# A change to a kernel

A Trainium2 kernel in raw Bass. Each change is traced through the code before it is run; then its result is given, and at the end why.

## The inputs

The reference program's inputs, by name, type and shape:

~~~text
x: float32 [4, 512, 128]
ctx_1024: float32 [4, 77, 128]
L0_xattn_Wq: float32 [128, 128]
L0_xattn_bq: float32 [128]
L0_xattn_Wk: float32 [128, 128]
L0_xattn_bk: float32 [128]
L0_xattn_Wv: float32 [128, 128]
L0_xattn_bv: float32 [128]
L0_xattn_Wo: float32 [128, 128]
L0_xattn_bo: float32 [128]
L0_ffn_w_router: float32 [8, 128]
L0_ffn_Wg: float32 [8, 256, 128]
L0_ffn_Wu: float32 [8, 256, 128]
L0_ffn_Wd: float32 [8, 128, 256]
L0_ffn_sg: float32 [256, 128]
L0_ffn_su: float32 [256, 128]
L0_ffn_sd: float32 [128, 256]
L1_attn_W_qkv: float32 [384, 128]
L1_xattn_ln_media_w: float32 [128]
L1_xattn_ln_media_b: float32 [128]
L1_xattn_ln_lat_w: float32 [128]
L1_xattn_ln_lat_b: float32 [128]
L1_xattn_Wq: float32 [128, 1024]
L1_xattn_bq: float32 [1024]
L1_xattn_Wkv: float32 [128, 2048]
L1_xattn_bkv: float32 [2048]
L1_xattn_Wout: float32 [1024, 128]
L1_xattn_bout: float32 [128]
L1_ffn_cn_w1: float32 [128, 128]
L1_ffn_cn_b1: float32 [128]
L1_ffn_cn_w2: float32 [128, 64]
L1_ffn_cn_b2: float32 [64]
L1_ffn_cn_w3: float32 [64, 32]
L1_ffn_cn_b3: float32 [32]
L1_ffn_cn_w4: float32 [32, 1]
L1_ffn_cn_b4: float32 [1]
L1_ffn_gc_w1: float32 [128, 64]
L1_ffn_gc_b1: float32 [64]
L1_ffn_gc_w2: float32 [64, 32]
L1_ffn_gc_b2: float32 [32]
L1_ffn_gc_w3: float32 [32, 1]
L1_ffn_gc_b3: float32 [1]
L1_ffn_adaptive_range: float32 [1]
~~~

## The kernel

This version passes the check below. Parts that the changes do not touch are left out, as marked.

~~~python
from contextlib import ExitStack
import concourse.bass as bass
from concourse import mybir
F32 = mybir.dt.float32
F32R = mybir.dt.float32r
U32 = mybir.dt.uint32
ACT = mybir.ActivationFunctionType
ALU = mybir.AluOpType
AX = mybir.AxisListType
P = 128
B, S, D = 4, 512, 128
NT = S // P
TILES = B * NT
CK = 77
NH = 16
DH = D // NH
DW = 64
INNER = NH * DW
NHP = NH // 2
PAIRS = B * NHP
KEYS = S + CK
KEYS_PAD = KEYS + 1
KB = (KEYS + P - 1) // P
E, HID = 8, 256
EXPERTS = E + 1
HB = HID // P
CYCLES = 3
LN_EPS = 1e-5
COS_EPS = 1e-8
L2_EPS = 1e-12
KSUM_EPS = 1e-6
LN_SCALE = 65536.0
SCALE_N = DH ** -0.5
SCALE_W = DW ** -0.5
D_NORMS = [("D", 0), ("D", 1), ("lat", 0), ("D", 2), ("lat", 1), ("D", 3), ("lat", 2), ("lat", 3)]
LN_KEYS = ([("A", b) for b in range(B)] + [("media", 0)] + [("B", b) for b in range(B)]
           + [("C", b) for b in range(B)] + D_NORMS
           + [("E", b) for b in range(B)] + [("F", b) for b in range(B)])
LN = {key: n for n, key in enumerate(LN_KEYS)}
# ... lines 40 to 57 left out
LAST_ROUTER = 3
BIAS_ROW = 5
# ... lines 60 to 64 left out
        for kind, b in between0(tt):
# ... lines 66 to 80 left out
        for kind, b in between0(tt):
# ... lines 82 to 97 left out
LA, LV = lane_a_tasks(), lane_v_tasks()
SLOTS = 2 * KB
STEPS = PAIRS
MAX_UNITS = {0: [0], 1: [1, 2], 2: [3, 4], 3: [5], 4: [6, 7], 5: [8, 9]}
# ... lines 102 to 107 left out
    b, hp = divmod(p, NHP)
# ... lines 109 to 116 left out
def splits(tasks, slot):
    now = [(key, 0) for key in tasks.get(slot, []) if key[0] in ("Q", "K", "Kt")]
    return ([(key, 1) for key in tasks.get(slot - 1, []) if key[0] in ("Q", "K")] + now
            + [(key, 1) for key, _ in now if key[0] == "Kt"])
PROLOGUE = ([("Q", 0), ("K", 0), ("Kt", 0), ("V", 0, 0), ("V", 0, 1), ("max", 0), ("max", 1), ("V", 0, 2), ("max", 2),
             ("max", 3), ("V", 0, 3), ("max", 4), ("max", 5), ("V", 0, 4), ("max", 6), ("max", 7), ("V", 0, 5), ("max", 8),
             ("max", 9), ("c", 0), ("Q", 1), ("V", 0, 6), ("K", 1), ("V", 0, 7), ("Kt", 1), ("V", 0, 8), ("V", 0, 9)])
EPILOGUE = [("oT", PAIRS - 1), ("yE", B - 1)]
def proj_tasks():
    t = [key for key in PROLOGUE if key[0] != "max"]
    for p in range(STEPS):
        for slot in range(SLOTS):
            t += step_tasks(p).get(slot, [])
    return {key: n for n, key in enumerate(t + EPILOGUE)}
PJ = proj_tasks()
def decoder(nc, x, ctx, wq0, bq0, wk0, bk0, wv0, bv0, wo0, bo0, w_router, w_g, w_u, w_d, s_g, s_u, s_d, w_qkv,
            med_w, med_b, lat_w, lat_b, wq1, bq1, wkv1, bkv1, wout1, bout1,
            cw1, cb1_, cw2, cb2_, cw3, cb3_, cw4, cb4_, gw1, gb1, gw2, gb2, gw3, gb3, arange, out):
    es = ExitStack()
    with es:
        def sb(name, shape, dt=F32):
            return es.enter_context(nc.sbuf_tensor(name, shape, dt))
        def sem(name):
            return es.enter_context(nc.semaphore(name))
        X_EVEN, X_ODD = sb("X_EVEN", [P, TILES, D]), sb("X_ODD", [P, TILES, D])
        XS = {"0": X_EVEN, "A": X_ODD, "B": X_EVEN, "C": X_ODD, "D": X_EVEN, "E": X_ODD}
        xt_at = nc.sbuf_base
        XT = sb("XT", [P, B, S])
        Y = sb("Y", [P, B, NT, D])
        BIG = sb("BIG", [P, 6656])
        reg_at = nc.sbuf_base
        REG = sb("REG", [P, 6400])
        st = sb("st", [P, 2, NT, 6])
        mv = sb("mv", [P, len(LN), NT, 2])
        ve = sb("ve", [P, len(LN), NT])
        rs = sb("rs", [P, len(LN), NT])
        ident = sb("ident", [P, P])
        ones = sb("ones", [P, P])
        half_neg = sb("half_neg", [P, NT])
# ... lines 156 to 161 left out
        wq0s, wk0s, wv0s, wo0s = (sb(n, [P, P]) for n in ("wq0s", "wk0s", "wv0s", "wo0s"))
        b0s = sb("b0s", [P, 3])
        bo0s = sb("bo0s", [P, D])
        wqkvT = sb("wqkvT", [P, 3, P])
        wrT = sb("wrT", [P, E])
        lnw = sb("lnw", [P, 4])
        wq1s = sb("wq1s", [P, INNER])
        wout1s = sb("wout1s", [P, INNER // P, D])
        b1s = sb("b1s", [P, 3, INNER // P])
        bout1s = sb("bout1s", [P, D])
        CB0, CB1 = bo0s, bout1s
        bv0b = sb("bv0b", [P, P])
        cn1, cn2, cn3, cn4 = (sb(n, [P, P]) for n in ("cn1", "cn2", "cn3", "cn4"))
# ... lines 175 to 194 left out
        kse = sb("kse", [P, B])
        gsum = sb("gsum", [P, B])
        gact1, gact2 = sb("gact1", [64, B]), sb("gact2", [32, B])
        gth = sb("gth", [P, B])
        cA, cB = sb("cA", [P, 1]), sb("cB", [P, B])
        cbias = sb("cbias", [P, 2])
        MEDT = sb("MEDT", [P, B, KEYS_PAD - S])
        QA = [[sb(f"QA{r}{h}", [P, S], F32R) for h in range(2)] for r in range(3)]
        KA = [[sb(f"KA{r}{h}", [P, KEYS_PAD], F32R) for h in range(2)] for r in range(3)]
        QB = [[sb(f"QB{r}{h}", [P, S], F32R) for h in range(2)] for r in range(3)]
        KBt = [[sb(f"KB{r}{h}", [P, KEYS_PAD], F32R) for h in range(2)] for r in range(3)]
        mxm = sb("mxm", [P, 2, 2, NT])
        mxt = sb("mxt", [P, 2, 2, NT])
# ... lines 208 to 211 left out
        VXA = sb("VXA", [P, 2, KB, NH, DW + 1])
        NW = HB * EXPERTS * D
        vflat = VXA[:].rearrange("p a j h d -> p (a j h d)")
        up_weights = vflat[:, 0:2 * NW].rearrange("p (a k d) -> p a k d", a=2, d=P)
        wgT, wuT, wdT = (vflat[:, NW * n:NW * n + NW].rearrange("p (k d) -> p k d", d=P) for n in range(3))
        def over(name, at, shape):
            return nc.alloc_sbuf_tensor_at(name, shape, F32R, offset=at)
        UPHI = over("UPHI", reg_at, [P, 2, EXPERTS * HB, P])
        UPLO = over("UPLO", vxa_at, [P, 2, EXPERTS * HB, P])
        XHI = over("XHI", reg_at + 4 * (6400 - 2 * S), [P, 2, S])
        XLO = over("XLO", xt_at, [P, B, S])
        DG = Y[:].rearrange("p b t d -> p b (t d)")
        RBv = BIG[:, 0:2048].rearrange("p (b n) -> p b n", b=B)
        EX = BIG[:, 2048:6144].rearrange("p (r t n) -> p r t n", r=2, t=NT)
        GX = REG[:, 0:1024].rearrange("p (r n) -> p r n", r=2)
        SM = BIG[:, 0:2 * NH * CK].rearrange("p (r n) -> p r n", r=2)
        PT0 = BIG[0:CK, 2560:2560 + 2 * NH * P].rearrange("p (r h n) -> p r h n", r=2, h=NH)
        QT0 = vflat[:, 3 * NW:3 * NW + 2048].rearrange("p (b n) -> p b n", b=B)
        ctxT, k0T = (vflat[:, 3 * NW + n:3 * NW + n + B * CK].rearrange("p (b k) -> p b k", b=B) for n in (2048, 2048 + B * CK))
        ctxn = vflat[0:CK, 3 * NW + 2048 + 2 * B * CK:3 * NW + 2048 + 2 * B * CK + B * D].rearrange("p (b d) -> p b d", b=B)
        KBD = REG[:, 0:B * NH * CK].rearrange("p (b h k) -> p b h k", b=B, h=NH)
        bv1b = BIG[:, 5120:5120 + NHP * P].rearrange("p (c n) -> p c n", c=NHP)
        C0, C0T = Y, XT
        SG = BIG[:, 0:2048].rearrange("p (r n) -> p r n", r=4)
        HX = BIG[:, 2048:5120].rearrange("p (r k n) -> p r k n", r=3, k=HB)
        QK = BIG[:, 0:4096].rearrange("p (b t n) -> p b t n", b=B, t=NT)
        VXv = REG[:, 2048:2048 + B * NT * (D + 1)].rearrange("p (b t n) -> p b t n", b=B, t=NT)
        KVB = BIG[:, 4096:4096 + B * (D + NH)].rearrange("p (b n) -> p b n", b=B)
        SSQ = BIG[:, 4672:4672 + B * 128].rearrange("p (b n) -> p b n", b=B)
        SQ = REG[:, 0:1024].rearrange("p (r t n) -> p r t n", r=2, t=2)
        QTD = XT
        LAT, LATT = Y, XT
        PX = BIG[:, 0:2048].rearrange("p (r n) -> p r n", r=4)
        CT = BIG[:, 2048:2048 + 2 * NT * P].rearrange("p (r t n) -> p r t n", r=2, t=NT)
        OT = REG[:, 0:NHP * S].rearrange("p (c n) -> p c n", c=NHP)
        wkv1s = REG[:, 6400 - 2 * INNER:6400]
        FS = XT
# ... lines 249 to 251 left out
        TH = REG[:, 0:2048].rearrange("p (b n) -> p b n", b=B)
        CP = REG[:, 2048:4096].rearrange("p (b n) -> p b n", b=B)
        PS = es.enter_context(nc.psum_tensor("PS", [P, 8, 512], F32))
        def bank_a(n):
            return PS[:, 4 + n % 2, :]
        def bank_v(n):
            return PS[:, 6 + n % 2, :]
        x_in = [sem(f"x_in{b}") for b in range(B)]
        ctx_in, w0_in, moe_in, qkv_in, perc_in, cn_in, wkv_in = (sem(n) for n in ("ctx_in", "w0_in", "moe_in", "qkv_in", "perc_in", "cn_in", "wkv_in"))
        consts = sem("consts")
        a_full, a_free, v_full, v_free = (sem(n) for n in ("a_full", "a_free", "v_full", "v_free"))
        var_ready, rstd_ready, x_ready = sem("var_ready"), sem("rstd_ready"), sem("x_ready")
        dve_seq, act_seq = sem("dve_seq"), sem("act_seq")
        sq_ready, ss_ready, rn_ready, diag_ready = (sem(n) for n in ("sq_ready", "ss_ready", "rn_ready", "diag_ready"))
        dots_ready, sim_ready, exp_ready = sem("dots_ready"), sem("sim_ready"), sem("exp_ready")
        xr_ready = sem("xr_ready")
        uphi_ready, uplo_ready, xhi_ready, xlo_ready = (sem(n) for n in ("uphi_ready", "uplo_ready", "xhi_ready", "xlo_ready"))
        kbd_ready, kbd_more, bv1_ready, bvb_ready = (sem(n) for n in ("kbd_ready", "kbd_more", "bv1_ready", "bvb_ready"))
        s0_ready, s0_sub, p0_ready, pv0_full, pv0_free = (sem(n) for n in ("s0_ready", "s0_sub", "p0_ready", "pv0_full", "pv0_free"))
        dl_ready, th_ready = sem("dl_ready"), sem("th_ready")
        g_ready, u_ready, silu_ready, h_ready = (sem(n) for n in ("g_ready", "u_ready", "silu_ready", "h_ready"))
        qkv_ready, qk_copied, vx_ready, sqq_ready, ssq_ready, lnorm_ready, qkn_ready, kvb_ready = (
            sem(n) for n in ("qkv_ready", "qk_copied", "vx_ready", "sqq_ready", "ssq_ready", "lnorm_ready", "qkn_ready", "kvb_ready"))
        pj_full, pj_free, hi_ready, lo_ready = (sem(n) for n in ("pj_full", "pj_free", "hi_ready", "lo_ready"))
        mu_full, mu_free, cm_ready = (sem(n) for n in ("mu_full", "mu_free", "cm_ready"))
        c_in = [sem(f"c_in{r}") for r in range(3)]
        sw_ready, pw_ready, pv_ready, on_ready = (sem(n) for n in ("sw_ready", "pw_ready", "pv_ready", "on_ready"))
        gs_ready, coef_ready, state_ready, out_sem = (sem(n) for n in ("gs_ready", "coef_ready", "state_ready", "out_sem"))
        block = es.enter_context(nc.Block())
        N_W0, N_MOE, N_QKV, N_PERC, N_CN = 16 * 8, 16 * 6, 16 * 2, 16 * 10, 16 * 15
        N_CONST = 19
        N_POOL = 22
        N_E_OPERANDS = 20
        def xtile(k, b):
            return XS[k][:, NT * b:NT * b + NT, :]
        @block.sync
        def _(sp):
# ... lines 289 to 291 left out
            for dst, src in ((wq0s, wq0), (wk0s, wk0), (wv0s, wv0), (wo0s, wo0)):
                sp.dma_start(dst[:], src).then_inc(w0_in, 16)
            for n, src in enumerate((bq0, bk0, bv0)):
                sp.dma_start(b0s[:, n:n + 1], src.rearrange("(p a) -> p a", a=1)).then_inc(w0_in, 16)
# ... lines 296 to 303 left out
            for n, src in enumerate((med_w, med_b, lat_w, lat_b)):
                sp.dma_start(lnw[:, n:n + 1], src.rearrange("(p a) -> p a", a=1)).then_inc(perc_in, 16)
            sp.dma_start(wq1s[:], wq1).then_inc(perc_in, 16)
            sp.dma_start(wout1s[:], wout1).then_inc(perc_in, 16)
            sp.dma_start(b1s[:, 0, :], bq1).then_inc(perc_in, 16)
# ... lines 309 to 337 left out
        def _(pool):
# ... lines 339 to 362 left out
            def settled(ins):
                setup[0] += 1
                ins.then_inc(bvb_ready, 1)
                pool.wait_ge(bvb_ready, setup[0])
            def last_layers():
                pool.wait_ge(cn_in, N_CN)
                settled(pool.tensor_copy(cn4[0:32, :], w4col[:, 0:1].broadcast_to([32, P])))
                settled(pool.tensor_copy(gn3[:], w4col[:, 1:2].broadcast_to([32, P])))
            def rstd(key):
                n = LN[key]
                rows = CK if key[0] == "media" else P
                pool.wait_ge(var_ready, n + 1)
                pool.tensor_tensor(rs[0:rows, n, :], ve[0:rows, n, :], half_neg[0:rows, 0:NT], ALU.pow).then_inc(rstd_ready, 1)
# ... lines 376 to 391 left out
            rstd(("media", 0))
            pool.wait_ge(v_free, LV["k0",] + 1)
            for b in range(1, B):
                pool.tensor_tensor(KBD[:, b], k0T[:, b, :].unsqueeze(1).broadcast_to([P, NH, CK]),
                                   hmask[:].unsqueeze(2).broadcast_to([P, NH, CK]), ALU.mult).then_inc(kbd_more, 1)
            pool.wait_ge(v_free, LV["cb0",] + 1)
            def residual0(b):
                pool.wait_ge(a_full, LA["xT", "B", b] + 1)
                pool.tensor_tensor(xtile("A", b), xtile("A", b), CB0[:].unsqueeze(1).broadcast_to([P, NT, D]), ALU.add).then_inc(xr_ready, 1)
            for b in range(B - 1):
                residual0(b)
            def split_x(b):
                pool.wait_ge(xhi_ready, b + 1)
                pool.wait_ge(v_full, LV["router", b] + 1)
                pool.tensor_tensor(XLO[:, b, :], XT[:, b, :], XHI[:, b % 2, :].bitcast(F32), ALU.subtract).then_inc(xlo_ready, 1)
            def split_w(e):
                pool.wait_ge(uphi_ready, e + 1)
                blocks = slice(HB * e, HB * e + HB)
                pool.tensor_tensor(UPLO[:, :, blocks, :], up_weights[:, :, blocks, :], UPHI[:, :, blocks, :].bitcast(F32),
                                   ALU.subtract).then_inc(uplo_ready, 1)
            rstd(("B", 0))
            residual0(B - 1)
            split_x(0)
            rstd(("B", 1))
            split_x(1)
            rstd(("B", 2))
            for e in range(EXPERTS):
                split_w(e)
                if e == 2:
                    rstd(("B", 3))
            for b in range(B):
                rstd(("C", b))
                if b < 2:
                    split_x(b + 2)
            pool.wait_ge(v_full, LV["down", B - 1, E] + 1)
            settled(pool.memset(VXA[:, :, :, :, DW:DW + 1], 1.0))
            for key in D_NORMS:
                rstd(key)
            pool.wait_ge(v_free, LV["cb1",] + 1)
            for b in range(B):
                pool.wait_ge(x_ready, LN["lat", b] + 1)
                pool.tensor_tensor(xtile("D", b), xtile("D", b), CB1[:].unsqueeze(1).broadcast_to([P, NT, D]), ALU.add).then_inc(xr_ready, 1)
            last_layers()
            for p in range(STEPS):
                if p % NHP == 1 and p > 1:
# ... lines 437 to 441 left out
        def _(act):
            def evac(key, dst, rows=P, cols=512, func=ACT.Copy, shape=None, **kw):
                n = LA[key]
                act.wait_ge(a_full, n + 1)
                src = bank_a(n)[0:rows, 0:cols]
                if shape:
                    src = src.rearrange(shape[0], **shape[1])
                act.activation(dst, src, func, **kw).then_inc(a_free, 1)
            act.wait_ge(consts, N_CONST)
            for b in range(B):
# ... lines 452 to 466 left out
            def input0(b):
                evac(("xT", "B", b), XT[:, b, :])
            def queries0(b):
                evac(("qT0", b), QT0[:, b, :], func=ACT.Identity, bias=b0s[:, 0:1])
            def exp0(tt):
                act.wait_ge(s0_sub, tt + 1)
                act.activation(SM[:, tt % 2, :], SM[:, tt % 2, :], ACT.Exp, scale=SCALE_N).then_inc(p0_ready, 1)
            def exp_top(b):
                act.wait_ge(dl_ready, b + 1)
                act.activation(th0[:, b, :], dl[:, b, :], ACT.Exp).then_inc(th_ready, 1)
            input0(0)
            def split_x(b):
                act.wait_ge(a_free, LA["xT", "C", b] + 1)
                if b >= 2:
                    act.wait_ge(u_ready, HB * EXPERTS * (b - 1))
                act.activation(XHI[:, b % 2, :], XT[:, b, :], ACT.Copy).then_inc(xhi_ready, 1)
            queries0(0)
            exp0(0)
            for tt in range(TILES):
# ... lines 486 to 491 left out
                for kind, b in between0(tt):
# ... lines 493 to 496 left out
                    elif kind == "q":
                        queries0(b)
                    elif kind == "media":
                        act.wait_ge(perc_in, N_PERC)
                        evac(("mediaT",), MEDT[:, :, 0:CK], cols=B * CK, shape=("p (b k) -> p b k", {"k": CK}),
                             func=ACT.Identity, scale=lnw[:, 0:1], bias=lnw[:, 1:2])
                    elif kind == "xC":
                        evac(("xT", "C", b), XT[:, b, :])
                        split_x(b)
                for kind, b in between0(tt - 1):
                    if kind == "route":
                        exp_top(b)
            act.wait_ge(moe_in, N_MOE)
            act.wait_ge(s0_ready, TILES)
            for e in range(EXPERTS):
                blocks = slice(HB * e, HB * e + HB)
                act.activation(UPHI[:, :, blocks, :], up_weights[:, :, blocks, :], ACT.Copy).then_inc(uphi_ready, 1)
                if e == 1:
                    evac(("xT", "C", B - 2), XT[:, B - 2, :])
                    evac(("cT", B - 1), C0T[:, B - 1, :])
            for n in range(B * EXPERTS * HB):
                act.wait_ge(g_ready, n + 1)
                if n >= 4:
                    act.wait_ge(h_ready, n - 3)
                act.activation(SG[:, n % 4, :], PS[:, n % 2, :], ACT.Silu).then_inc(silu_ready, 1)
                if n == HB:
                    exp_top(B - 2)
                if n == HB * EXPERTS:
                    split_x(2)
                if n == 2 * HB * EXPERTS:
                    split_x(3)
                if n == HB * (LAST_ROUTER + 2) - 1:
                    evac(("xT", "C", B - 1), XT[:, B - 1, :])
                    exp_top(B - 1)
            for b in range(B):
                evac(("xT", "D", b), XT[:, b, :])
            act.wait_ge(h_ready, B * EXPERTS * HB)
            act.wait_ge(v_full, LV["down", B - 1, E] + 1)
            for b in range(B):
                for t in range(NT):
                    act.wait_ge(qkv_ready, NT * b + t + 1)
                    act.activation(QK[:, b, t, :], PS[:, t, 0:2 * D], ACT.Copy).then_inc(qk_copied, 1)
                act.wait_ge(qk_copied, NT * (b + 1))
                if b >= 1:
# ... lines 541 to 544 left out
            for b in range(B):
                act.wait_ge(ssq_ready, b + 1)
                act.activation(SSQ[:, b], SSQ[:, b], ACT.Ln, scale=LN_SCALE).then_inc(act_seq, 1)
            for b in range(B):
                act.wait_ge(act_seq, b + 1)
                act.activation(SSQ[:, b], SSQ[:, b], ACT.Exp, scale=-0.5, bias=lnb[:]).then_inc(lnorm_ready, 1)
            for b in range(B):
                act.wait_ge(qkn_ready, b + 1)
                qk = QK[:, b].rearrange("p t n -> p (t n)")
                act.activation(qk, qk, ACT.Exp).then_inc(act_seq, 1)
            for b in range(B):
                act.wait_ge(act_seq, B + b + 1)
                qk = QK[:, b].rearrange("p t n -> p (t n)")
                act.activation(qk, qk, ACT.Ln, bias=ones[:, 0:1]).then_inc(act_seq, 1)
            for b in range(B):
                evac(("qT", b), QTD[:, b, :])
            for b in range(B):
                evac(("latT", b), LATT[:, b, :], func=ACT.Identity, scale=lnw[:, 2:3], bias=lnw[:, 3:4])
            act.activation(MEDT[:, :, CK:CK + 1], MEDT[:, :, CK - 1:CK], ACT.Copy).then_inc(act_seq, 1)
            def hi(key, h):
                kind, p = key
                r, hp = p % 3, p % NHP
                n = PJ[key]
                own, other = slice(DW * h, DW * h + DW), slice(DW * (1 - h), DW * (1 - h) + DW)
                act.wait_ge(pj_full, n + 1)
                if p >= 3 and kind == "Q" and h == 0:
                    act.wait_ge(sw_ready, SLOTS * (p - 2))
                if kind == "Q":
                    dsts, width, bias = (QA[r][h][own, :], QB[r][h][own, :]), S, b1s[own, 0, hp:hp + 1]
                elif kind == "K":
                    dsts, width, bias = (KA[r][h][own, 0:S], KA[r][h][other, 0:S]), S, b1s[own, 1, hp:hp + 1]
                else:
                    dsts, width, bias = (KA[r][h][own, S:KEYS_PAD], KA[r][h][other, S:KEYS_PAD]), KEYS_PAD - S, b1s[own, 1, hp:hp + 1]
                for dst in dsts:
                    act.activation(dst, PS[own, 6 + n % 2, 0:width], ACT.Identity, bias=bias).then_inc(hi_ready, 1)
            act.wait_ge(a_full, LA["latT", B - 1] + 1)
            for p in range(2):
                for kind in ("Q", "K", "Kt"):
# ... lines 583 to 614 left out
        def _(dve):
            count = [0]
            def link(ins):
                count[0] += 1
                ins.then_inc(dve_seq, 1)
                dve.wait_ge(dve_seq, count[0])
            def norm_stats(key, src, rows=P):
                n = LN[key]
                for t in range(NT):
                    ins = dve.bn_stats(out=st[0:rows, n % 2, t, :], in_=src[0:rows, t, :])
                link(ins)
                for t in range(NT):
                    ins = dve.bn_aggr(out=mv[0:rows, n, t, :], in_=st[0:rows, n % 2, t, :])
                link(ins)
                dve.tensor_scalar_add(ve[0:rows, n, :], mv[0:rows, n, :, 1], LN_EPS).then_inc(var_ready, 1)
            def norm_apply(key, src, dst, rows=P):
                n = LN[key]
                dve.wait_ge(rstd_ready, n + 1)
                for t in range(NT):
                    ins = dve.tensor_scalar(dst[0:rows, t, :], src[0:rows, t, :], mv[0:rows, n, t, 0:1], rs[0:rows, n, t:t + 1],
                                            ALU.subtract, ALU.mult)
                ins.then_inc(x_ready, 1)
            def norm(key, src, dst, rows=P):
                norm_stats(key, src, rows)
                norm_apply(key, src, dst, rows)
# ... lines 640 to 650 left out
            def sims(b):
                for j in range(NT):
                    n = NT * b + j
                    dve.wait_ge(a_free, LA["rb", b] + 1)
                    link(dve.tensor_scalar(GX[:, n % 2, :], RBv[:, b, :], rn[:, n:n + 1], 1.0 / COS_EPS, ALU.mult, ALU.min))
                    dve.wait_ge(dots_ready, n + 1)
                    dve.wait_ge(sq_ready, TILES)
                    if b >= 2:
                        dve.wait_ge(v_full, LV["oA", b - 2] + 1)
                    dve.tensor_tensor(EX[:, b % 2, j, :], PS[:, j, :], GX[:, n % 2, :], ALU.mult).then_inc(sim_ready, 1)
# ... lines 661 to 715 left out
            def y_b(b):
                n = LV["yB", b]
                dve.wait_ge(v_full, n + 1)
                dve.wait_ge(xr_ready, b + 1)
                dve.tensor_tensor(Y[:, b], bank_v(n).rearrange("p (t d) -> p t d", t=NT), xtile("A", b), ALU.add).then_inc(v_free, 1)
                dve.wait_ge(v_free, n + 1)
                norm_stats(("B", b), Y[:, b])
            def divide0(tt):
                b, t = divmod(tt, NT)
                dve.wait_ge(pv0_full, tt + 1)
                o = PS[:, 3, 0:NH * (DH + 1)].rearrange("p (h d) -> p h d", h=NH)
                link(dve.reciprocal(r0[:, tt % 2, :], o[:, :, DH]))
                dve.tensor_tensor(C0[:, b, t, :].rearrange("p (h d) -> p h d", h=NH), o[:, :, 0:DH],
                                  r0[:, tt % 2, :].unsqueeze(2).broadcast_to([P, NH, DH]), ALU.mult).then_inc(pv0_free, 1)
# ... lines 730 to 768 left out
                    norm_apply(("B", tt // NT - 1), Y[:, tt // NT - 1], xtile("B", tt // NT - 1))
# ... lines 770 to 778 left out
            def gate(n):
                e_all, k = divmod(n, HB)
                dve.wait_ge(silu_ready, n + 1)
                dve.wait_ge(u_ready, n + 1)
                if e_all >= 3:
                    dve.wait_ge(v_full, LV["down", (e_all - 3) // EXPERTS, (e_all - 3) % EXPERTS] + 1)
                dve.tensor_tensor(HX[:, e_all % 3, k, :], PS[:, 2 + n % 2, :], SG[:, n % 4, :], ALU.mult).then_inc(h_ready, 1)
# ... lines 786 to 809 left out
                    norm_apply(("B", B - 1), Y[:, B - 1], xtile("B", B - 1))
# ... lines 811 to 855 left out
            def apply_d(key):
                kind, b = key
                if kind == "D":
                    norm_apply(key, Y[:, b], xtile("D", b))
                else:
                    norm_apply(key, xtile("D", b), LAT[:, b])
# ... lines 862 to 868 left out
                    norm_stats(key, xtile("D", b))
# ... lines 870 to 887 left out
            def value(key):
                _, b, u = key
                n = PJ[key]
                j, half = divmod(u, 2)
                rows = min(P, KEYS - P * j)
                dve.wait_ge(pj_full, n + 1)
                dve.tensor_copy(VXA[0:rows, b % 2, j, 8 * half:8 * half + 8, 0:DW],
                                PS[0:rows, 6 + n % 2, :].rearrange("p (h d) -> p h d", h=8)).then_inc(pj_free, 1)
            def c_rows(key):
                p = key[1]
                n = PJ[key]
                dve.wait_ge(pj_full, n + 1)
                if p >= 2:
                    dve.wait_ge(c_in[(p - 2) % 3], 32 * ((p - 2) // 3 + 1))
                dve.tensor_scalar_mul(crow[:, p % 2, :], PS[0:2 * NT, 6 + n % 2, 0:P], -1.0).then_inc(pj_free, 1)
# ... lines 903 to 916 left out
                    dve.tensor_tensor(Y[:, b], PS[:, 6 + n % 2, :].rearrange("p (t d) -> p t d", t=NT), xtile("D", b), ALU.add).then_inc(pj_free, 1)
                    dve.wait_ge(pj_free, n + 1)
                    norm(("E", b), Y[:, b], xtile("E", b))
            def maxima(p, u):
                h, m = divmod(u, 5)
                g = 10 * p + u
                dve.wait_ge(mu_full, g + 1)
                if m < NT:
                    dve.tensor_reduce(mxm[:, p % 2, h, m:m + 1], PS[:, 2 + g % 2, :], AX.X, ALU.max).then_inc(mu_free, 1)
                else:
                    dve.tensor_reduce(mxt[:, p % 2, h, :], PS[:, 2 + g % 2, 0:NT * (KEYS_PAD - S)].rearrange("p (t k) -> p t k", t=NT),
                                      AX.X, ALU.max).then_inc(mu_free, 1)
                    dve.wait_ge(mu_free, g + 1)
                    dve.tensor_tensor(cmx[:, p % 2, h, :], mxm[:, p % 2, h, :], mxt[:, p % 2, h, :], ALU.max).then_inc(cm_ready, 1)
            def head_out(head):
                p, h = divmod(head, 2)
                b = p // NHP
                o = PS[:, 4 + head % 2, 0:NT * (DW + 1)].rearrange("p (t d) -> p t d", t=NT)
                dve.wait_ge(pv_ready, KB * (head + 1))
                link(dve.reciprocal(rden[:, head % 2, :], o[:, :, DW]))
                if p >= 2:
                    dve.wait_ge(pj_full, PJ["oT", p - 2] + 1)
                dve.tensor_tensor(CT[:, p % 2, :, DW * h:DW * h + DW], o[:, :, 0:DW],
                                  rden[:, head % 2, :].unsqueeze(2).broadcast_to([P, NT, DW]), ALU.mult).then_inc(on_ready, 1)
# ... lines 941 to 977 left out
            def back(b):
                n = LV["back", b]
                dve.wait_ge(v_full, n + 1)
                dve.tensor_tensor(Y[:, b], bank_v(n).rearrange("p (t d) -> p t d", t=NT), xtile("E", b), ALU.add).then_inc(v_free, 1)
                dve.wait_ge(v_free, n + 1)
                norm_stats(("F", b), Y[:, b])
                if b:
                    norm_apply(("F", b - 1), Y[:, b - 1], xtile("0", b - 1))
            for c in range(CYCLES):
                for b in range(B):
                    if c == CYCLES - 1 and b >= 2:
                        back(b - 2)
                    dve.wait_ge(a_free, LA["cn", c, 3, b] + 1)
                    link(dve.tensor_scalar(CP[:, b, :], TH[:, b, :], cA[:], cB[:, b:b + 1], ALU.mult, ALU.add))
                    n = LV["twist", c, b]
                    dve.wait_ge(v_full, n + 1)
                    dve.tensor_tensor(CP[:, b, :], CP[:, b, :], bank_v(n), ALU.mult).then_inc(v_free, 1)
                    dve.wait_ge(v_free, n + 1)
# ... lines 996 to 1000 left out
        def _(pe):
            def lane_a(key, emit):
                n = LA[key]
                if n >= 2:
                    pe.wait_ge(a_free, n - 1)
                emit(bank_a(n)).then_inc(a_full, 1)
            def lane_v(key, emit):
                n = LV[key]
                if n >= 2:
                    pe.wait_ge(v_free, n - 1)
                emit(bank_v(n)).then_inc(v_full, 1)
            def mm(dst, lhsT, rhs, start=True, stop=True, **kw):
                return pe.matmul(dst, lhsT, rhs, start=start, stop=stop, **kw)
            def transposes(srcs, rows=P):
                def emit(bank):
                    for n, src in enumerate(srcs):
                        ins = pe.transpose(bank[0:src.shape[1], rows * n:rows * n + rows], src, ident[0:rows, 0:rows])
                    return ins
                return emit
            def tiles_of(x3):
                return [x3[:, t, :] for t in range(NT)]
# ... lines 1022 to 1025 left out
            def dots(b):
                pe.wait_ge(diag_ready, b + 1)
                lane_a(("rb", b), lambda bank: mm(bank, ones[:], DG[:, b, :]))
                pe.wait_ge(a_free, LA["xT", "A", b] + 1)
                for j in range(NT):
                    if b:
                        pe.wait_ge(sim_ready, NT * (b - 1) + j + 1)
                    mm(PS[:, j, :], XT[:, b, P * j:P * j + P], XT[:, b, :]).then_inc(dots_ready, 1)
            def out_a(b):
                pe.wait_ge(exp_ready, NT * (b + 1))
                def emit(bank):
                    for i in range(NT):
                        for j in range(NT):
                            ins = mm(bank[:, P * i:P * i + P], EX[:, b % 2, j, P * i:P * i + P], XS["0"][:, NT * b + j, :],
                                     start=j == 0, stop=j == NT - 1)
                    return ins
                lane_v(("oA", b), emit)
# ... lines 1043 to 1048 left out
                def v0(bank):
                    for b in range(B):
                        ins = mm(bank[0:CK, D * b:D * b + D], ctxT[:, b, :], wv0s[:])
                    return ins
# ... lines 1053 to 1062 left out
            def input0(b):
                pe.wait_ge(x_ready, LN["A", b] + 1)
                lane_a(("xT", "B", b), transposes(tiles_of(xtile("A", b))))
            def queries0(b):
                pe.wait_ge(a_free, LA["xT", "B", b] + 1)
                lane_a(("qT0", b), lambda bank: mm(bank, wq0s[:], XT[:, b, :]))
            def input_c(b):
                pe.wait_ge(x_ready, LN["B", b] + 1)
                lane_a(("xT", "C", b), transposes(tiles_of(xtile("B", b))))
            def route(b):
                pe.wait_ge(a_free, LA["xT", "C", b] + 1)
                pe.wait_ge(qkv_in, N_QKV)
                def router(bank):
                    for t in range(NT):
                        ins = mm(bank[:, E * t:E * t + E], XT[:, b, P * t:P * t + P], wrT[:])
                    return ins
                lane_v(("router", b), router)
            def scores0(tt):
                b, t = divmod(tt, NT)
                pe.wait_ge(a_free, LA["qT0", b] + 1)
                if b == 0:
                    pe.wait_ge(kbd_ready, 1)
                else:
                    pe.wait_ge(kbd_more, b)
                if tt:
                    pe.wait_ge(s0_sub, tt)
                for n, (h0, hn) in enumerate(((0, 6), (6, 6), (12, 4))):
                    ins = mm(PS[:, n, 0:hn * CK], QT0[:, b, P * t:P * t + P], KBD[:, b, h0:h0 + hn, :].rearrange("p h k -> p (h k)"))
                ins.then_inc(s0_ready, 1)
            def turn0(tt):
                pe.wait_ge(p0_ready, tt + 1)
                sm = SM[:, tt % 2, :].rearrange("p (h k) -> p h k", k=CK)
                for g in range(4):
                    lane = lane_a if g % 2 == 0 else lane_v
                    lane(("pT", tt, g), transposes([sm[:, 4 * g + i, :] for i in range(4)]))
            def weigh0(tt):
                b = tt // NT
                pe.wait_ge(a_free, LA["pT", tt, 2] + 1)
                pe.wait_ge(v_free, LV["pT", tt, 3] + 1)
                if tt:
                    pe.wait_ge(pv0_free, tt)
                for h in range(NH):
                    ins = mm(PS[:, 3, (DH + 1) * h:(DH + 1) * (h + 1)], PT0[:, tt % 2, h, :], v0x[:, b, h, :])
                ins.then_inc(pv0_full, 1)
            def c_t(b):
                pe.wait_ge(pv0_free, NT * b + NT)
                lane_a(("cT", b), transposes([C0[:, b, t, :] for t in range(NT)]))
            def y_b(b):
                pe.wait_ge(a_free, LA["cT", b] + 1)
                def emit(bank):
                    for t in range(NT):
                        ins = mm(bank[:, P * t:P * t + P], C0T[:, b, P * t:P * t + P], wo0s[:])
                    return ins
                lane_v(("yB", b), emit)
# ... lines 1117 to 1145 left out
            def up(e_all):
                b, e = divmod(e_all, EXPERTS)
                if b == 0:
                    pe.wait_ge(uplo_ready, e + 1)
                if e == 0:
                    pe.wait_ge(xlo_ready, b + 1)
                def product(bank, a, block):
                    mm(bank, UPHI[:, a, block, :], XHI[:, b % 2, :], stop=False)
                    mm(bank, UPHI[:, a, block, :], XLO[:, b, :], start=False, stop=False)
                    return mm(bank, UPLO[:, a, block, :], XHI[:, b % 2, :], start=False)
                for k in range(HB):
                    n = HB * e_all + k
                    if n >= 2:
                        pe.wait_ge(silu_ready, n - 1)
                    product(PS[:, n % 2, :], 0, HB * e + k).then_inc(g_ready, 1)
                    if n >= 2:
                        pe.wait_ge(h_ready, n - 1)
                    product(PS[:, 2 + n % 2, :], 1, HB * e + k).then_inc(u_ready, 1)
            def down(e_all):
                b, e = divmod(e_all, EXPERTS)
                pe.wait_ge(h_ready, HB * (e_all + 1))
                def emit(bank):
                    for t in range(NT):
                        for k in range(HB):
                            ins = mm(bank[:, P * t:P * t + P], HX[:, e_all % 3, k, P * t:P * t + P], wdT[:, HB * e + k, :],
                                     start=k == 0, stop=k == HB - 1)
                    return ins
                lane_v(("down", b, e), emit)
            def bias_row():
                pe.wait_ge(bv1_ready, 1)
                pe.wait_ge(perc_in, N_PERC)
                def emit(bank):
                    for c in range(NHP):
                        ins = mm(bank[:, 0:D], bv1b[:, c, :], wout1s[:, c, :], start=c == 0, stop=c == NHP - 1)
                    return ins
                lane_v(("cb1",), emit)
            pe.wait_ge(s0_sub, TILES)
            up(0)
            y_b(B - 1)
# ... lines 1185 to 1204 left out
            for b in range(B):
                pe.wait_ge(act_seq, 2 * B + b + 1)
                lane_a(("qT", b), transposes([QK[:, b, t, 0:D] for t in range(NT)]))
                def kv(bank):
                    for t in range(NT):
                        ins = mm(bank[:, 0:D + 1], QK[:, b, t, D:2 * D], VXv[:, b, t, :], start=t == 0, stop=t == NT - 1)
                    return ins
                lane_v(("kv", b), kv)
            for b in range(B):
                pe.wait_ge(a_free, LA["qT", b] + 1)
                pe.wait_ge(kvb_ready, b + 1)
                for h in range(2):
                    def emit(bank):
                        for t in range(2):
                            tt = 2 * h + t
                            ins = mm(bank[:, (D + NH) * t:(D + NH) * (t + 1)], QTD[:, b, P * tt:P * tt + P], KVB[:, b, :])
                        return ins
                    lane_v(("oD", b, h), emit)
            for b in range(B):
                pe.wait_ge(x_ready, LN["lat", b] + 1)
                lane_a(("latT", b), transposes(tiles_of(LAT[:, b])))
            pe.wait_ge(v_free, LV["oD", B - 1, 1] + 1)
            pe.wait_ge(vx_ready, TILES)
            pe.wait_ge(act_seq, 3 * B + 1)
            pe.wait_ge(bvb_ready, N_E_OPERANDS)
            pe.wait_ge(a_free, LA["latT", B - 1] + 1)
            pe.wait_ge(wkv_in, 16)
            def s_wide(p, slot):
                g = SLOTS * p + slot
                h, j = divmod(slot, KB)
                r, rows = p % 3, min(P, KEYS - P * j)
                if slot == 0:
                    pe.wait_ge(c_in[r], 32 * (p // 3 + 1))
                if g >= 2:
                    pe.wait_ge(pw_ready, g - 1)
                dst = PS[0:rows, g % 2, :]
                mm(dst, KA[r][h][:, P * j:P * j + rows], QA[r][h][:], stop=False)
                mm(dst, KBt[r][h][:, P * j:P * j + rows], QB[r][h][:], start=False).then_inc(sw_ready, 1)
            def pv(g):
                p, slot = divmod(g, SLOTS)
# ... lines 1245 to 1257 left out
            def max_unit(p, u):
                h, m = divmod(u, 5)
                g, r = 10 * p + u, p % 3
                if u == 0:
                    pe.wait_ge(hi_ready, 12 * (p + 1))
                    pe.wait_ge(pj_free, PJ["Kt", p] + 1)
                if g >= 2:
                    pe.wait_ge(mu_free, g - 1)
# ... lines 1266 to 1272 left out
            def task(key):
                n = PJ[key]
                if n >= 2:
                    pe.wait_ge(pj_free, n - 1)
                bank = PS[:, 6 + n % 2, :]
                kind = key[0]
                if kind == "Q":
                    b, hp = divmod(key[1], NHP)
                    ins = mm(bank, wq1s[:, P * hp:P * hp + P], LATT[:, b, :])
                elif kind == "K":
                    b, hp = divmod(key[1], NHP)
                    ins = mm(bank, wkv1s[:, P * hp:P * hp + P], LATT[:, b, :])
                elif kind == "Kt":
                    b, hp = divmod(key[1], NHP)
                    ins = mm(bank[:, 0:KEYS_PAD - S], wkv1s[:, P * hp:P * hp + P], MEDT[:, b, :])
                elif kind == "V":
                    _, b, u = key
                    j, half = divmod(u, 2)
                    rows = min(P, KEYS - P * j)
                    keys = LATT[:, b, P * j:P * j + P] if j < NT else MEDT[:, b, 0:CK]
                    ins = mm(bank[0:rows, :], keys, wkv1s[:, INNER + 512 * half:INNER + 512 * half + 512])
                elif kind == "c":
                    p = key[1]
                    pe.wait_ge(cm_ready, 2 * (p + 1))
                    ins = pe.transpose(bank[0:2 * NT, 0:P], cmx[:, p % 2].rearrange("p h t -> p (h t)"), ident[:])
                elif kind == "oT":
                    p = key[1]
# ... lines 1300 to 1302 left out
                else:
                    b = key[1]
                    pe.wait_ge(pj_free, PJ["oT", NHP * b + NHP - 1] + 1)
                    for t in range(NT):
                        for c in range(NHP):
# ... lines 1308 to 1335 left out
            def back(b):
                pe.wait_ge(state_ready, B * (CYCLES - 1) + b + 1)
                lane_v(("back", b), transposes([FS[:, b, P * t:P * t + P] for t in range(NT)]))
# ... lines 1339 to 1359 left out
_INS = ["x", "ctx_1024", "L0_xattn_Wq", "L0_xattn_bq", "L0_xattn_Wk", "L0_xattn_bk", "L0_xattn_Wv", "L0_xattn_bv",
# ... lines 1361 to 1366 left out
def kernel(**inputs):
# ... lines 1368 to 1372 left out
    def blocks(w):
        return w.reshape(-1, P, w.shape[-1]).transpose(1, 0, 2)
# ... lines 1375 to 1383 left out
    for name in _INS:
# ... lines 1385 to 1387 left out
        args.append(nc.dram_tensor(f"in_{name}", a.shape, mybir.dt.from_np(a.dtype), kind="ExternalInput").ap())
    args.append(nc.dram_tensor("out", (B, S, D), F32, kind="ExternalOutput").ap())
# ... lines 1390 to 1393 left out
~~~

## The check

Each version is built for the chip and then run in the instruction-level simulator with its race detector on. The run must end, and the outputs must be finite and agree with the reference within bounds. A version can fail by a data race, a semaphore race, a deadlock, NaN or inf, wrong values, a read of memory that it has not written, or a refusal by the build. The simulator fills memory that was never written with NaN and refuses most reads of bytes that still belong to an earlier tile.

## Change 1, to the kernel above

~~~diff
--- before.py
+++ after.py
@@ -138,11 +138,14 @@
             return es.enter_context(nc.sbuf_tensor(name, shape, dt))
         def sem(name):
             return es.enter_context(nc.semaphore(name))
-        X_EVEN, X_ODD = sb("X_EVEN", [P, TILES, D]), sb("X_ODD", [P, TILES, D])
+        X_EVEN = sb("X_EVEN", [P, TILES, D])
+        x_odd_at = nc.sbuf_base
+        X_ODD = sb("X_ODD", [P, TILES, D])
         XS = {"0": X_EVEN, "A": X_ODD, "B": X_EVEN, "C": X_ODD, "D": X_EVEN, "E": X_ODD}
         xt_at = nc.sbuf_base
         XT = sb("XT", [P, B, S])
         Y = sb("Y", [P, B, NT, D])
+        big_at = nc.sbuf_base
         BIG = sb("BIG", [P, 6656])
         reg_at = nc.sbuf_base
         REG = sb("REG", [P, 6400])
@@ -165,6 +168,7 @@
         wqkvT = sb("wqkvT", [P, 3, P])
         wrT = sb("wrT", [P, E])
         lnw = sb("lnw", [P, 4])
+        wq1_at = nc.sbuf_base
         wq1s = sb("wq1s", [P, INNER])
         wout1s = sb("wout1s", [P, INNER // P, D])
         b1s = sb("b1s", [P, 3, INNER // P])
@@ -198,6 +202,7 @@
         gth = sb("gth", [P, B])
         cA, cB = sb("cA", [P, 1]), sb("cB", [P, B])
         cbias = sb("cbias", [P, 2])
+        medt_at = nc.sbuf_base
         MEDT = sb("MEDT", [P, B, KEYS_PAD - S])
         QA = [[sb(f"QA{r}{h}", [P, S], F32R) for h in range(2)] for r in range(3)]
         KA = [[sb(f"KA{r}{h}", [P, KEYS_PAD], F32R) for h in range(2)] for r in range(3)]
@@ -220,6 +225,10 @@
         UPLO = over("UPLO", vxa_at, [P, 2, EXPERTS * HB, P])
         XHI = over("XHI", reg_at + 4 * (6400 - 2 * S), [P, 2, S])
         XLO = over("XLO", xt_at, [P, B, S])
+        WQHI, WQLO = over("WQHI", big_at + 4 * 5184, [P, INNER]), over("WQLO", wq1_at, [P, INNER])
+        MEDHI, MEDLO = over("MEDHI", big_at + 4 * 6208, [P, B, KEYS_PAD - S]), over("MEDLO", medt_at, [P, B, KEYS_PAD - S])
+        WKVHI, WKVLO = over("WKVHI", big_at + 4 * 3072, [P, 2 * INNER]), over("WKVLO", reg_at + 4 * (6400 - 2 * INNER), [P, 2 * INNER])
+        LATHI, LATLO = over("LATHI", x_odd_at, [P, B, S]), over("LATLO", xt_at, [P, B, S])
         DG = Y[:].rearrange("p b t d -> p b (t d)")
         RBv = BIG[:, 0:2048].rearrange("p (b n) -> p b n", b=B)
         EX = BIG[:, 2048:6144].rearrange("p (r t n) -> p r t n", r=2, t=NT)
@@ -265,6 +274,7 @@
         sq_ready, ss_ready, rn_ready, diag_ready = (sem(n) for n in ("sq_ready", "ss_ready", "rn_ready", "diag_ready"))
         dots_ready, sim_ready, exp_ready = sem("dots_ready"), sem("sim_ready"), sem("exp_ready")
         xr_ready = sem("xr_ready")
+        wide_hi, wide_lo, lathi_ready, latlo_ready, med_ready = (sem(n) for n in ("wide_hi", "wide_lo", "lathi_ready", "latlo_ready", "med_ready"))
         uphi_ready, uplo_ready, xhi_ready, xlo_ready = (sem(n) for n in ("uphi_ready", "uplo_ready", "xhi_ready", "xlo_ready"))
         kbd_ready, kbd_more, bv1_ready, bvb_ready = (sem(n) for n in ("kbd_ready", "kbd_more", "bv1_ready", "bvb_ready"))
         s0_ready, s0_sub, p0_ready, pv0_full, pv0_free = (sem(n) for n in ("s0_ready", "s0_sub", "p0_ready", "pv0_full", "pv0_free"))
@@ -279,6 +289,9 @@
         gs_ready, coef_ready, state_ready, out_sem = (sem(n) for n in ("gs_ready", "coef_ready", "state_ready", "out_sem"))
         block = es.enter_context(nc.Block())
         N_W0, N_MOE, N_QKV, N_PERC, N_CN = 16 * 8, 16 * 6, 16 * 2, 16 * 10, 16 * 15
+        WIDE = ([(wq1s[:, 512 * n:512 * n + 512], WQHI[:, 512 * n:512 * n + 512], WQLO[:, 512 * n:512 * n + 512]) for n in range(2)]
+                + [(MEDT[:], MEDHI[:], MEDLO[:])]
+                + [(wkv1s[:, 512 * n:512 * n + 512], WKVHI[:, 512 * n:512 * n + 512], WKVLO[:, 512 * n:512 * n + 512]) for n in range(4)])
         N_CONST = 19
         N_POOL = 22
         N_E_OPERANDS = 20
@@ -409,6 +422,13 @@
                 blocks = slice(HB * e, HB * e + HB)
                 pool.tensor_tensor(UPLO[:, :, blocks, :], up_weights[:, :, blocks, :], UPHI[:, :, blocks, :].bitcast(F32),
                                    ALU.subtract).then_inc(uplo_ready, 1)
+            def split_wide(n):
+                whole, lead, rest = WIDE[n]
+                pool.wait_ge(wide_hi, n + 1)
+                pool.tensor_tensor(rest, whole, lead.bitcast(F32), ALU.subtract).then_inc(wide_lo, 1)
+            def split_lat(b):
+                pool.wait_ge(lathi_ready, b + 1)
+                pool.tensor_tensor(LATLO[:, b, :], LATT[:, b, :], LATHI[:, b, :].bitcast(F32), ALU.subtract).then_inc(latlo_ready, 1)
             rstd(("B", 0))
             residual0(B - 1)
             split_x(0)
@@ -423,10 +443,22 @@
                 rstd(("C", b))
                 if b < 2:
                     split_x(b + 2)
+                if b == 0:
+                    for n in range(3):
+                        split_wide(n)
             pool.wait_ge(v_full, LV["down", B - 1, E] + 1)
             settled(pool.memset(VXA[:, :, :, :, DW:DW + 1], 1.0))
             for key in D_NORMS:
                 rstd(key)
+                if key == ("D", 3):
+                    split_wide(3)
+                elif key == ("lat", 2):
+                    split_wide(4)
+                    split_lat(0)
+            split_wide(5)
+            split_wide(6)
+            for b in range(1, B):
+                split_lat(b)
             pool.wait_ge(v_free, LV["cb1",] + 1)
             for b in range(B):
                 pool.wait_ge(x_ready, LN["lat", b] + 1)
@@ -500,6 +532,8 @@
                         act.wait_ge(perc_in, N_PERC)
                         evac(("mediaT",), MEDT[:, :, 0:CK], cols=B * CK, shape=("p (b k) -> p b k", {"k": CK}),
                              func=ACT.Identity, scale=lnw[:, 0:1], bias=lnw[:, 1:2])
+                        act.wait_ge(a_free, LA["mediaT",] + 1)
+                        act.activation(MEDT[:, :, CK:CK + 1], MEDT[:, :, CK - 1:CK], ACT.Copy).then_inc(med_ready, 1)
                     elif kind == "xC":
                         evac(("xT", "C", b), XT[:, b, :])
                         split_x(b)
@@ -514,6 +548,8 @@
                 if e == 1:
                     evac(("xT", "C", B - 2), XT[:, B - 2, :])
                     evac(("cT", B - 1), C0T[:, B - 1, :])
+            def split_wide(n):
+                act.activation(WIDE[n][1], WIDE[n][0], ACT.Copy).then_inc(wide_hi, 1)
             for n in range(B * EXPERTS * HB):
                 act.wait_ge(g_ready, n + 1)
                 if n >= 4:
@@ -523,6 +559,11 @@
                     exp_top(B - 2)
                 if n == HB * EXPERTS:
                     split_x(2)
+                if n == HB * EXPERTS + 2:
+                    act.wait_ge(v_full, LV["cb1",] + 1)
+                    act.wait_ge(med_ready, 1)
+                    for m in range(3):
+                        split_wide(m)
                 if n == 2 * HB * EXPERTS:
                     split_x(3)
                 if n == HB * (LAST_ROUTER + 2) - 1:
@@ -558,9 +599,14 @@
                 act.activation(qk, qk, ACT.Ln, bias=ones[:, 0:1]).then_inc(act_seq, 1)
             for b in range(B):
                 evac(("qT", b), QTD[:, b, :])
+            act.wait_ge(v_full, LV["oD", B - 1, 1] + 1)
+            act.wait_ge(wkv_in, 16)
+            for n in range(3, 7):
+                split_wide(n)
             for b in range(B):
                 evac(("latT", b), LATT[:, b, :], func=ACT.Identity, scale=lnw[:, 2:3], bias=lnw[:, 3:4])
-            act.activation(MEDT[:, :, CK:CK + 1], MEDT[:, :, CK - 1:CK], ACT.Copy).then_inc(act_seq, 1)
+                act.wait_ge(a_free, LA["latT", b] + 1)
+                act.activation(LATHI[:, b, :], LATT[:, b, :], ACT.Copy).then_inc(lathi_ready, 1)
             def hi(key, h):
                 kind, p = key
                 r, hp = p % 3, p % NHP
@@ -1011,6 +1057,10 @@
                 emit(bank_v(n)).then_inc(v_full, 1)
             def mm(dst, lhsT, rhs, start=True, stop=True, **kw):
                 return pe.matmul(dst, lhsT, rhs, start=start, stop=stop, **kw)
+            def product(dst, a_hi, a_lo, b_hi, b_lo):
+                mm(dst, a_hi, b_hi, stop=False)
+                mm(dst, a_hi, b_lo, start=False, stop=False)
+                return mm(dst, a_lo, b_hi, start=False)
             def transposes(srcs, rows=P):
                 def emit(bank):
                     for n, src in enumerate(srcs):
@@ -1149,18 +1199,15 @@
                     pe.wait_ge(uplo_ready, e + 1)
                 if e == 0:
                     pe.wait_ge(xlo_ready, b + 1)
-                def product(bank, a, block):
-                    mm(bank, UPHI[:, a, block, :], XHI[:, b % 2, :], stop=False)
-                    mm(bank, UPHI[:, a, block, :], XLO[:, b, :], start=False, stop=False)
-                    return mm(bank, UPLO[:, a, block, :], XHI[:, b % 2, :], start=False)
+                parts = XHI[:, b % 2, :], XLO[:, b, :]
                 for k in range(HB):
                     n = HB * e_all + k
                     if n >= 2:
                         pe.wait_ge(silu_ready, n - 1)
-                    product(PS[:, n % 2, :], 0, HB * e + k).then_inc(g_ready, 1)
+                    product(PS[:, n % 2, :], UPHI[:, 0, HB * e + k, :], UPLO[:, 0, HB * e + k, :], *parts).then_inc(g_ready, 1)
                     if n >= 2:
                         pe.wait_ge(h_ready, n - 1)
-                    product(PS[:, 2 + n % 2, :], 1, HB * e + k).then_inc(u_ready, 1)
+                    product(PS[:, 2 + n % 2, :], UPHI[:, 1, HB * e + k, :], UPLO[:, 1, HB * e + k, :], *parts).then_inc(u_ready, 1)
             def down(e_all):
                 b, e = divmod(e_all, EXPERTS)
                 pe.wait_ge(h_ready, HB * (e_all + 1))
@@ -1225,10 +1272,9 @@
                 lane_a(("latT", b), transposes(tiles_of(LAT[:, b])))
             pe.wait_ge(v_free, LV["oD", B - 1, 1] + 1)
             pe.wait_ge(vx_ready, TILES)
-            pe.wait_ge(act_seq, 3 * B + 1)
             pe.wait_ge(bvb_ready, N_E_OPERANDS)
             pe.wait_ge(a_free, LA["latT", B - 1] + 1)
-            pe.wait_ge(wkv_in, 16)
+            pe.wait_ge(wide_lo, 5)
             def s_wide(p, slot):
                 g = SLOTS * p + slot
                 h, j = divmod(slot, KB)
@@ -1276,21 +1322,25 @@
                     pe.wait_ge(pj_free, n - 1)
                 bank = PS[:, 6 + n % 2, :]
                 kind = key[0]
-                if kind == "Q":
+                if kind in ("Q", "K", "Kt"):
                     b, hp = divmod(key[1], NHP)
-                    ins = mm(bank, wq1s[:, P * hp:P * hp + P], LATT[:, b, :])
-                elif kind == "K":
-                    b, hp = divmod(key[1], NHP)
-                    ins = mm(bank, wkv1s[:, P * hp:P * hp + P], LATT[:, b, :])
-                elif kind == "Kt":
-                    b, hp = divmod(key[1], NHP)
-                    ins = mm(bank[:, 0:KEYS_PAD - S], wkv1s[:, P * hp:P * hp + P], MEDT[:, b, :])
+                    pe.wait_ge(latlo_ready, b + 1)
+                    cols = slice(P * hp, P * hp + P)
+                    if kind == "Q":
+                        ins = product(bank, WQHI[:, cols], WQLO[:, cols], LATHI[:, b, :], LATLO[:, b, :])
+                    elif kind == "K":
+                        ins = product(bank, WKVHI[:, cols], WKVLO[:, cols], LATHI[:, b, :], LATLO[:, b, :])
+                    else:
+                        ins = product(bank[:, 0:KEYS_PAD - S], WKVHI[:, cols], WKVLO[:, cols], MEDHI[:, b, :], MEDLO[:, b, :])
                 elif kind == "V":
                     _, b, u = key
+                    pe.wait_ge(latlo_ready, b + 1)
+                    pe.wait_ge(wide_lo, 7)
                     j, half = divmod(u, 2)
+                    cols = slice(INNER + 512 * half, INNER + 512 * half + 512)
                     rows = min(P, KEYS - P * j)
-                    keys = LATT[:, b, P * j:P * j + P] if j < NT else MEDT[:, b, 0:CK]
-                    ins = mm(bank[0:rows, :], keys, wkv1s[:, INNER + 512 * half:INNER + 512 * half + 512])
+                    hi, lo = (LATHI[:, b, P * j:P * j + P], LATLO[:, b, P * j:P * j + P]) if j < NT else (MEDHI[:, b, 0:CK], MEDLO[:, b, 0:CK])
+                    ins = product(bank[0:rows, :], hi, lo, WKVHI[:, cols], WKVLO[:, cols])
                 elif kind == "c":
                     p = key[1]
                     pe.wait_ge(cm_ready, 2 * (p + 1))
~~~

### Trace

1. The hunks, in order.
 - Allocation: `x_odd_at`, `big_at`, `wq1_at` and `medt_at` record `nc.sbuf_base`. No tensor is added.
 - Overlays, all F32R: WQHI at BIG 5184, WQLO on wq1s, MEDHI at BIG 6208, MEDLO on MEDT, WKVHI at BIG 3072, WKVLO on wkv1s, LATHI on X_ODD, LATLO on XT.
 - Five semaphores, and a `WIDE` list of seven pieces.
 - Pool: `split_wide` and `split_lat`, placed after `rstd(("C", 0))` and inside and after the D_NORMS loop.
 - ACT: the MEDT pad column moves to the media step (`med_ready`); pieces 0-2 at n = 20; pieces 3-6 after qT; LATHI after each latT. One `act_seq` increment goes.
 - PE: `product` is generalised, the wait on `act_seq` 13 is dropped, `wkv_in` is replaced by `wide_lo` 5, and Q, K, Kt and V become three-pass products.

2. Extents. WQHI is 5184..6208 and MEDHI is 6208..6520 (4*78 = 312), inside 6656. WKVHI is 3072..5120. SSQ ends at 4672+512 = 5184, PX at 2048, CT at 2048+1024 = 3072, HX at 5120. So WQHI and MEDHI avoid SG, HX, KVB and SSQ; WKVHI avoids PX and CT. WQHI does cross bv1b (5120..6144), and both WQHI and MEDHI cross PT0 (2560..6656). WKVHI crosses QK (batch 3), KVB and SSQ. Those crossings need ordering.

3. Can pieces 0-2 overwrite live bytes? At n = 20 ACT has passed `act.wait_ge(g_ready, 21)`. The weigh0 matmuls precede that work on PE. The Trainium skill says matmuls start and complete in program order, so PT0's reads are over. bv1b is read by `bias_row`, and `act.wait_ge(v_full, LV["cb1",] + 1)` covers it.

4. Does that wait deadlock? The Silu for n = 20 is issued before the `if`, giving `silu_ready` 21, and PE can go on to n = 22, whose `silu_ready` need is 21. The place of `bias_row` is in left-out lines; `BIAS_ROW = 5` is printed, but its use is not. On Pool, the printed stretch from the KBD products onwards contains no `bv1_ready` increment, so the new waits do not hold back one seen there. Nothing printed closes a cycle.

5. Pool around that point: `rstd(C,0)`, `split_x(2)`, then pieces 0-2 wait for `wide_hi` 1..3. ACT reaches n = 20 needing up(10), which is batch 1: it needs `xlo_ready` 2, given before the EXPERTS loop. `split_x(3)` comes after `rstd(C,1)` and is needed only at up(27). DVE needs rstd C1 only after batch 1's downs. No loop.

6. MEDT. The evac writes 0:77 on ACT; ACT waits `a_free` for mediaT, copies column 76 to 77 and raises `med_ready`. At n = 20 ACT waits `med_ready` 1 before reading all 78 columns. wq1s was covered by ACT's `perc_in` wait at the same media step. Every byte of the source has a writer. The old PE reader of MEDT now uses MEDHI and MEDLO.

7. In-place rests. Pool reads `whole` and `lead`, and writes `rest` on the bytes of `whole`, element for element, after `wide_hi`; ACT's read of `whole` is complete by then. This holds if `wq1_at` and `medt_at` are the true starts. lnw is 16 bytes and cbias 8 bytes per partition, so a rounding at the start of an allocation would shift them. Whether `sbuf_base` includes padding is builder behaviour not shown; `vxa_at`'s surroundings are left out. This remains a risk, not a finding.

8. Pieces 3-6. ACT waits `v_full` for oD(3,1). PE issued qT and kv (QK readers) and all oD (KVB readers) earlier, so QK and KVB are finished. SSQ was consumed before `qkn_ready`, which leads through ACT to the same chain. ACT also waits `wkv_in` 16 before reading wkv1s, and Pool follows through `wide_hi`. The lost PE wait on `wkv_in` is therefore carried by `wide_lo`.

9. Pool in D_NORMS: D0, D1, lat0, D2, lat1, D3, then piece 3 waits `wide_hi` 4. `var_ready` for D3 means that DVE has consumed oD(3,*), so ACT's oD wait can be met. After lat2 come piece 4 and `split_lat(0)`, which needs latT 0, hence `x_ready` for lat0. That rstd is already given, and norms apply in LN order because `x_ready` is cumulative. The lat3 rstd is not needed for latT 0. Then 5, 6 and `split_lat(1..3)` run after lat3. `wkv_in`'s DMA gate is in left-out lines.

10. LATHI on X_ODD. Batch b covers the same 512 columns as `xtile("C", b)`. Is the residual read over? ACT writes after latT b, which follows `x_ready` of lat b, which follows D b's statistics of Y; the residual sum itself is in left-out lines, but it must precede those statistics. At the other end, `norm(("E", b), ...)` writes X_ODD batch b after `pj_full` of yE b, and Q, K and V of batch b precede it on PE. A V prefetch for b+1 touches only columns of b+1. Closed.

11. LATLO on XT. ACT evacuates LATT b, waits `a_free`, copies LATHI and raises `lathi_ready`; Pool waits b+1, then subtracts in place. QTD's readers were finished by the oD wait. LATT's former readers are all replaced in the printed task code.

12. PE waits against operands. Q uses pieces 0-1, Kt piece 2, K and Kt pieces 3-4 (columns 0..1023): `wide_lo` 5 covers them. V uses columns 1024 + 512*half, pieces 5-6: `wide_lo` 7. `latlo_ready` b+1 covers LATHI and LATLO for b = 0..3. Could Pool's cores leave a half-done piece when the count rises? The Trainium skill says an instruction completes when all eight cores report done, so each increment covers its whole piece.

13. Operand legality. Both inputs of each pass are F32R, made by ACT or Pool writes at F32R. Kt moves 78 columns; V's last block has 77 stationary columns, the size `s_wide` uses for KA. Moving widths are 512 or 78, each within one bank. The Trainium skill says the first matmul of a group clears the bank's bits: start is set only on the first pass, and the group is closed before another uses that bank. GpSimd touches only SBUF here.

14. Refactored `up`: `parts` is (XHI, XLO), so the passes are hi·hi, hi·lo, lo·hi on the same blocks as before. `product` is defined earlier in the same function.

15. Removed increment. `act_seq` now ends at 4+4+4 = 12. Printed waits reach 2*B+b+1 = 12 at most; the wait for 13 left with it. Later uses in left-out lines are not visible.

16. Weighing. No printed line fails. The riskiest new access is LATHI on X_ODD, closed at the front by the latT and `x_ready` chain and at the back by DVE's `pj_full` wait before `norm(("E", b), ...)`. Left over are the address of the small-tensor overlays and the place of `bias_row`. The forecast is a pass.

Verdict before the run: it passes the check (chance of passing: 77 in 100).

### Result

The version was refused by the build.

~~~text
AssertionError: SBUF tensor WQLO_54 offset=111568 not aligned to 32
  line 1440, in kernel: decoder(nc, *args)
  line 228, in decoder: WQHI, WQLO = over("WQHI", big_at + 4 * 5184, [P, INNER]), over("WQLO", wq1_at, [P, INNER])
  line 223, in over: return nc.alloc_sbuf_tensor_at(name, shape, F32R, offset=at)
~~~

## Trying a fix

Step 7 found this: WQLO takes `wq1_at`, recorded after the 16-byte lnw, and 111568 = 32 * 3486 + 16. MEDLO, on `medt_at` after the 8-byte cbias, risks the same slip. A repair must start both bases on 32 bytes; behind REG, they do so without rounding offsets.

~~~diff
--- before.py
+++ after.py
@@ -150,4 +150,8 @@
         reg_at = nc.sbuf_base
         REG = sb("REG", [P, 6400])
+        wq1_at = nc.sbuf_base
+        wq1s = sb("wq1s", [P, INNER])
+        medt_at = nc.sbuf_base
+        MEDT = sb("MEDT", [P, B, KEYS_PAD - S])
         st = sb("st", [P, 2, NT, 6])
         mv = sb("mv", [P, len(LN), NT, 2])
@@ -169,6 +173,4 @@
         wrT = sb("wrT", [P, E])
         lnw = sb("lnw", [P, 4])
-        wq1_at = nc.sbuf_base
-        wq1s = sb("wq1s", [P, INNER])
         wout1s = sb("wout1s", [P, INNER // P, D])
         b1s = sb("b1s", [P, 3, INNER // P])
@@ -203,6 +205,4 @@
         cA, cB = sb("cA", [P, 1]), sb("cB", [P, B])
         cbias = sb("cbias", [P, 2])
-        medt_at = nc.sbuf_base
-        MEDT = sb("MEDT", [P, B, KEYS_PAD - S])
         QA = [[sb(f"QA{r}{h}", [P, S], F32R) for h in range(2)] for r in range(3)]
         KA = [[sb(f"KA{r}{h}", [P, KEYS_PAD], F32R) for h in range(2)] for r in range(3)]
~~~

The overlay at `reg_at` was already accepted, and REG's 25600 bytes keep 32-byte alignment. wq1s has 4096 bytes and MEDT 1248, both multiples of 32, so both bases name the real starts and later offsets keep their remainders and the space total. No access order changes. The refusal hid every simulated step, so a race or a cycle through left-out lines could still show, most likely around the wide splits or the X_ODD overlay. A pass is more likely than not. Chance of passing: 75 in 100.

The patched version passed the check.

Step 7 had not found the fault: it named the address as a risk from padding, not a start off 32 bytes. The run confirms that WQLO and MEDLO are accepted behind REG, and that the change's new waits pass in the simulator; the patched version was not run on a chip. The patch cures the placement and gives up neither an overlap nor a part of the change. Moving `MEDT` was not tested alone, so whether its old place would have been refused is not proven. The printed code shows no other place to mend.

## Why change 1 failed

The rule that decides the case is in the message: a tensor placed at a given offset must start on a multiple of 32 bytes. Before the change, the printed overlays stood at `reg_at` and `xt_at`, behind tensors whose sizes are multiples of 32 bytes, and at `vxa_at`, which is recorded in left-out lines. `wq1s` and `MEDT` carried no overlay, so nothing recorded where they began.

On a chip. The build refuses this version, so no program exists and nothing reaches a chip.

The trace in hindsight. Step 7 reached the place but stopped short. It asked only whether padding would separate the overlay from its tensor, did not ask which starts `over` accepts, and closed with "This remains a risk, not a finding". The 32-byte rule itself is in the message, not in a printed line; the element alignment of F32R alone would have allowed this address.

The code did show a warning. Of the four newly recorded offsets, `x_odd_at` and `big_at` follow large tensors whose sizes are multiples of 32 bytes, while `wq1_at` and `medt_at` follow runs of small tensors. How `vxa_at`, which serves UPLO in the passing kernel, comes to be aligned is in left-out lines.

Step 13, on operand legality, checked dtypes and widths but no start address. Step 16 named the address again as left over and still forecast a pass; its "No printed line fails" is false, since the printed line that places WQLO at `wq1_at` is the one refused. The build refusal did not test the trace's reasoning on synchronisation; the patched version, with the same waits, passed the check.

To carry over. When a change places a tensor at a recorded `nc.sbuf_base`, check that the offset passed, the recorded one plus anything added to it, is a multiple of 32 bytes, and be suspicious where the recorded one follows small tensors such as a 16-byte `lnw`.
